# Spreading the VectorE side of the attention-logit bound over the chunk loop of the first projection phase

A Trainium2 kernel in raw Bass, reviewed for correctness before it was run.

## The reference

~~~python
import numpy as np
import jax
import jax.numpy as jnp
def _softmax(x, axis=-1):
    return jax.nn.softmax(x, axis=axis)
def _gelu(x):
    return jax.nn.gelu(x, approximate=True)
def _silu(x):
    return jax.nn.silu(x)
def _sigmoid(x):
    return jax.nn.sigmoid(x)
def _layernorm(x, axis=-1, eps=1e-05):
    m = jnp.mean(x, axis=axis, keepdims=True)
    v = jnp.var(x, axis=axis, keepdims=True)
    return (x - m) / jnp.sqrt(v + eps)
def _scatter_add(tgt, idx, src, axis=0):
    return tgt.at[idx].add(src)
def _segment_sum(src, seg, n):
    return jax.ops.segment_sum(src, seg, n)
kernel_name = 'mk_hybrid_d1_jaxref_r8_d9f480'
def setup_inputs(seed: int=0):
    np.random.seed(seed)
    _w = jnp.asarray
    def _L0_attn_a_setup():
        import jax, jax.numpy as jnp
        import numpy as np
        B, S, D, H = (2, 256, 128, 16)
        HD = D // H
        key = jax.random.key(seed)
        ks = jax.random.split(key, 5)
        scale = 1.0 / np.sqrt(D)
        x = jax.random.normal(ks[0], (B, S, D), dtype=jnp.float32)
        W_Q = jax.random.uniform(ks[1], (D, D), jnp.float32, -scale, scale)
        W_K = jax.random.uniform(ks[2], (D, D), jnp.float32, -scale, scale)
        W_V = jax.random.uniform(ks[3], (D, D), jnp.float32, -scale, scale)
        W_O = jax.random.uniform(ks[4], (D, D), jnp.float32, -scale, scale)
        return {'x': x, 'W_Q': W_Q, 'W_K': W_K, 'W_V': W_V, 'W_O': W_O}
    _L0_attn_a_in = _L0_attn_a_setup()
    def _L0_attn_b_setup():
        import jax, jax.numpy as jnp
        import numpy as np
        HEADS = 16
        ROPE_BASE = 10000.0
        def _rope_tables(T, head_dim, dtype):
            half = head_dim // 2
            inv_freq = 1.0 / ROPE_BASE ** (jnp.arange(0, head_dim, 2, dtype=jnp.float32) / head_dim)
            t = jnp.arange(T, dtype=jnp.float32)
            freqs = t[:, None] * inv_freq[None, :]
            cos = jnp.cos(freqs).astype(dtype)[None, None]
            sin = jnp.sin(freqs).astype(dtype)[None, None]
            return (cos, sin)
        def _apply_rope(x, cos, sin):
            xe, xo = jnp.split(x, 2, axis=-1)
            return jnp.concatenate([xe * cos - xo * sin, xe * sin + xo * cos], axis=-1)
        key = jax.random.key(seed)
        k1, k2, k3 = jax.random.split(key, 3)
        B, T, D = (4, 512, 128)
        x = jax.random.normal(k1, (B, T, D), dtype=jnp.float32)
        w_qkv = jax.random.normal(k2, (3 * D, D), dtype=jnp.float32) * 0.02
        w_out = jax.random.normal(k3, (D, D), dtype=jnp.float32) * 0.02
        return {'x': x, 'w_qkv': w_qkv, 'w_out': w_out}
    _L0_attn_b_in = _L0_attn_b_setup()
    def _L0_ffn_setup():
        import jax, jax.numpy as jnp
        import numpy as np
        DIM = 128
        def _reference_tuple_inner(x, W_r, W_k, W_v, mu_r, mu_k):
            B, T, C = x.shape
            x_prev = jnp.concatenate([jnp.zeros((B, 1, C), x.dtype), x[:, :-1, :]], axis=1)
            xr = mu_r * x + (1.0 - mu_r) * x_prev
            xk = mu_k * x + (1.0 - mu_k) * x_prev
            r = jax.nn.sigmoid(jnp.einsum('btc,dc->btd', xr, W_r))
            k = jnp.einsum('btc,dc->btd', xk, W_k)
            k_act = jnp.square(jax.nn.relu(k))
            out = r * jnp.einsum('btc,dc->btd', k_act, W_v)
            new_state = x[:, -1, :]
            return (out, new_state)
        key = jax.random.key(seed)
        ks = jax.random.split(key, 6)
        B, T, C = (8, 256, DIM)
        x = jax.random.normal(ks[0], (B, T, C), dtype=jnp.float32)
        s = 1.0 / np.sqrt(C)
        W_r = jax.random.uniform(ks[1], (C, C), jnp.float32, -s, s)
        W_k = jax.random.uniform(ks[2], (C, C), jnp.float32, -s, s)
        W_v = jax.random.uniform(ks[3], (C, C), jnp.float32, -s, s)
        mu_r = jax.random.uniform(ks[4], (C,), jnp.float32)
        mu_k = jax.random.uniform(ks[5], (C,), jnp.float32)
        return {'x': x, 'W_r': W_r, 'W_k': W_k, 'W_v': W_v, 'mu_r': mu_r, 'mu_k': mu_k}
    _L0_ffn_in = _L0_ffn_setup()
    _d = {'L0_attn_a_x': _L0_attn_a_in['x'], 'L0_attn_a_W_Q': _L0_attn_a_in['W_Q'], 'L0_attn_a_W_K': _L0_attn_a_in['W_K'], 'L0_attn_a_W_V': _L0_attn_a_in['W_V'], 'L0_attn_a_W_O': _L0_attn_a_in['W_O'], 'L0_attn_b_w_qkv': _L0_attn_b_in['w_qkv'], 'L0_attn_b_w_out': _L0_attn_b_in['w_out'], 'L0_ffn_W_r': _L0_ffn_in['W_r'], 'L0_ffn_W_k': _L0_ffn_in['W_k'], 'L0_ffn_W_v': _L0_ffn_in['W_v'], 'L0_ffn_mu_r': _L0_ffn_in['mu_r'], 'L0_ffn_mu_k': _L0_ffn_in['mu_k']}
    _x0 = _d['L0_attn_a_x']
    _d['L0_attn_a_x'] = jax.random.normal(jax.random.fold_in(jax.random.key(seed), 1), (1, 2048, 128), dtype=_x0.dtype)
    del _x0
    return _d
def reference(L0_attn_a_x, L0_attn_a_W_Q, L0_attn_a_W_K, L0_attn_a_W_V, L0_attn_a_W_O, L0_attn_b_w_qkv, L0_attn_b_w_out, L0_ffn_W_r, L0_ffn_W_k, L0_ffn_W_v, L0_ffn_mu_r, L0_ffn_mu_k):
    def _L0_attn_a_ref(x, W_Q, W_K, W_V, W_O):
        import jax, jax.numpy as jnp
        import numpy as np
        B, S, D, H = (2, 256, 128, 16)
        HD = D // H
        b, s, d = x.shape
        Q = (x @ W_Q.T).reshape(b, s, H, HD).transpose(0, 2, 1, 3)
        K = (x @ W_K.T).reshape(b, s, H, HD).transpose(0, 2, 1, 3)
        V = (x @ W_V.T).reshape(b, s, H, HD).transpose(0, 2, 1, 3)
        attn = jnp.einsum('bhqd,bhkd->bhqk', Q, K) / jnp.sqrt(jnp.float32(HD))
        slopes = 1.0 / (2.0 ** 8) ** ((jnp.arange(H, dtype=jnp.float32) + 1) / H)
        pos = jnp.arange(s)
        rel = jnp.minimum(pos[None, :] - pos[:, None], 0).astype(jnp.float32)
        bias = slopes[:, None, None] * rel[None, :, :]
        causal = pos[None, :] <= pos[:, None]
        attn = jnp.where(causal[None, None], attn + bias[None], -jnp.inf)
        attn = jax.nn.softmax(attn, axis=-1)
        out = jnp.einsum('bhqk,bhkd->bhqd', attn, V)
        out = out.transpose(0, 2, 1, 3).reshape(b, s, d)
        return out @ W_O.T
    def _L0_attn_b_ref(x, w_qkv, w_out):
        import jax, jax.numpy as jnp
        import numpy as np
        HEADS = 16
        ROPE_BASE = 10000.0
        def _rope_tables(T, head_dim, dtype):
            half = head_dim // 2
            inv_freq = 1.0 / ROPE_BASE ** (jnp.arange(0, head_dim, 2, dtype=jnp.float32) / head_dim)
            t = jnp.arange(T, dtype=jnp.float32)
            freqs = t[:, None] * inv_freq[None, :]
            cos = jnp.cos(freqs).astype(dtype)[None, None]
            sin = jnp.sin(freqs).astype(dtype)[None, None]
            return (cos, sin)
        def _apply_rope(x, cos, sin):
            xe, xo = jnp.split(x, 2, axis=-1)
            return jnp.concatenate([xe * cos - xo * sin, xe * sin + xo * cos], axis=-1)
        B, T, D = x.shape
        H = HEADS
        hd = D // H
        scale = hd ** (-0.5)
        qkv = (x @ w_qkv.T).reshape(B, T, 3, H, hd)
        qkv = jnp.transpose(qkv, (2, 0, 3, 1, 4))
        q, k, v = (qkv[0], qkv[1], qkv[2])
        cos, sin = _rope_tables(T, hd, x.dtype)
        q = _apply_rope(q, cos, sin)
        k = _apply_rope(k, cos, sin)
        q_feat = jax.nn.elu(q * scale) + 1.0
        k_feat = jax.nn.elu(k) + 1.0
        kv = jnp.einsum('bhtd,bhtv->bhdv', k_feat, v)
        k_sum = k_feat.sum(axis=2)
        denom = jnp.maximum(jnp.einsum('bhtd,bhd->bht', q_feat, k_sum), 1e-06)
        out = jnp.einsum('bhtd,bhdv->bhtv', q_feat, kv) / denom[..., None]
        out = jnp.transpose(out, (0, 2, 1, 3)).reshape(B, T, D)
        return out @ w_out.T
    def _L0_ffn_ref(x, W_r, W_k, W_v, mu_r, mu_k):
        import jax, jax.numpy as jnp
        import numpy as np
        DIM = 128
        def _reference_tuple_inner(x, W_r, W_k, W_v, mu_r, mu_k):
            B, T, C = x.shape
            x_prev = jnp.concatenate([jnp.zeros((B, 1, C), x.dtype), x[:, :-1, :]], axis=1)
            xr = mu_r * x + (1.0 - mu_r) * x_prev
            xk = mu_k * x + (1.0 - mu_k) * x_prev
            r = jax.nn.sigmoid(jnp.einsum('btc,dc->btd', xr, W_r))
            k = jnp.einsum('btc,dc->btd', xk, W_k)
            k_act = jnp.square(jax.nn.relu(k))
            out = r * jnp.einsum('btc,dc->btd', k_act, W_v)
            new_state = x[:, -1, :]
            return (out, new_state)
        return _reference_tuple_inner(x, W_r, W_k, W_v, mu_r, mu_k)[0]
    x = L0_attn_a_x
    x = x + _L0_attn_a_ref(_layernorm(x, axis=-1), L0_attn_a_W_Q, L0_attn_a_W_K, L0_attn_a_W_V, L0_attn_a_W_O)
    x = x + _L0_ffn_ref(_layernorm(x, axis=-1), L0_ffn_W_r, L0_ffn_W_k, L0_ffn_W_v, L0_ffn_mu_r, L0_ffn_mu_k)
    x = x + _L0_attn_b_ref(_layernorm(x, axis=-1), L0_attn_b_w_qkv, L0_attn_b_w_out)
    x = x + _L0_ffn_ref(_layernorm(x, axis=-1), L0_ffn_W_r, L0_ffn_W_k, L0_ffn_W_v, L0_ffn_mu_r, L0_ffn_mu_k)
    return x
_drawn_inputs = setup_inputs
def setup_inputs(seed=0):
    import zlib
    import numpy as np
    out = dict(_drawn_inputs(seed))
    spreads = {}
    factors = {'L0_attn_b_w_qkv': 8.0, 'L0_attn_b_w_out': 8.0, 'L0_ffn_mu_r': 3.133}
    for name, (base, spread) in spreads.items():
        noise = np.random.default_rng([zlib.crc32(name.encode()), seed]).standard_normal(out[name].shape)
        drawn = base * np.exp(spread * noise) if base else spread * noise
        out[name] = jnp.asarray(drawn.astype(out[name].dtype))
    for name, factor in factors.items():
        out[name] = (out[name] * factor).astype(out[name].dtype)
    return out
~~~

## The kernel before

This version deadlocked:

~~~text
DeadlockException: Deadlock detected!
simulate(): machine quiescent with 31 timeline(s) still parked — deadlock:
  core 0 I-1396: parked on SemWait { wait: SyncWait { sync_type: semaphore, id: 165, ant_name: Some("bound_psum"), wait_mode: sem_ge_imm, wait_value: Some(1), wait_reg: None }, receive_overhead_ns: 7 }
  core 0 I-1398: parked on DeviceAcquire { device: Engine { engine: DVE, component: WAIT_STAGE }, role: OTHER, parts: DeviceParts { mask: 65535, mode: 0 } }
  core 0 I-1400: parked on DeviceAcquire { device: Engine { engine: DVE, component: WAIT_STAGE }, role: OTHER, parts: DeviceParts { mask: 65535, mode: 0 } }
  core 0 I-1402: parked on DeviceAcquire { device: Engine { engine: DVE, component: WAIT_STAGE }, role: OTHER, parts: DeviceParts { mask: 65535, mode: 0 } }
  core 0 I-1404: parked on DeviceAcquire { device: Engine { engine: DVE, component: WAIT_STAGE }, role: OTHER, parts: DeviceParts { mask: 65535, mode: 0 } }
  core 0 I-1405: parked on DeviceAcquire { device: Engine { engine: DVE, component: WAIT_STAGE }, role: OTHER, parts: DeviceParts { mask: 65535, mode: 0 } }
  core 0 I-1406: parked on DeviceAcquire { device: Engine { engine: DVE, component: WAIT_STAGE }, role: OTHER, parts: DeviceParts { mask: 65535, mode: 0 } }
  core 0 I-1407: parked on DeviceAcquire { device: Engine { engine: DVE, component: WAIT_STAGE }, role: OTHER, parts: DeviceParts { mask: 65535, mode: 0 } }
[cut]
~~~

Parts that the change does not touch are left out, as marked.

~~~python
from contextlib import ExitStack
import numpy as np
import concourse.bass as bass
from concourse import mybir
F32 = mybir.dt.float32
BF16 = mybir.dt.bfloat16
F32R = mybir.dt.float32r
I32 = mybir.dt.int32
ALU = mybir.AluOpType
ACT = mybir.ActivationFunctionType
AX = mybir.AxisListType
P = 128
T = 2048
D = 128
H = 16
HD = D // H
TILES = T // P
CH = 512
NCH = T // CH
TPC = CH // P
G = H // 4
PAIRS = H // 2
EPS = 1e-5
HALVES = 2
PROD_ROWS = HALVES * HALVES * HD
POS_ROWS = 4
SHIFT_ROW = PROD_ROWS + POS_ROWS
ROWS = SHIFT_ROW + HALVES
CONST_ROWS = ROWS - PROD_ROWS
SIDE = 64
BOUND = 30.0
V1 = HD + 1
WARM_UP = 2
W_Q, W_K, W_V, W_O, W_R, W_KK, W_VV, W_QKV, W_OUT, MU_R, MU_K = (
    0, 128, 256, 384, 512, 640, 768, 896, 1280, 1408, 1409)
N_W = 1410
W_FIRST = W_O
C_ID, C_SAME, C_TRI, C_BLK, C_HM, C_CQ, C_SQ, C_CK, C_SK = 0, 128, 256, 384, 512, 528, 656, 784, 912
N_C = 1040
C_FIRST = C_TRI
B_ID, B_TRI = 0, 128
N_B = 256
def program(nc, x_in, w_in, c_in, cb_in, krow_in, qrow_in, out):
    with ExitStack() as ctx:
        def sb(name, shape, dt):
            return ctx.enter_context(nc.sbuf_tensor(name, shape, dt))
        def sem(name):
            return ctx.enter_context(nc.semaphore(name))
        ps = ctx.enter_context(nc.psum_tensor("ps", [P, 8, CH], F32))
# ... lines 50 to 53 left out
        o_inv = sb("o_inv", [P, 4 * TPC], F32)
        att = sb("att", [P, (1 + NCH * G) * TPC * 4 * HD], F32)
        w = sb("w", [P, N_W], F32)
        cs = sb("cs", [P, N_C], F32)
        cb = sb("cb", [P, N_B], BF16)
        stats = sb("stats", [P, NCH, TPC, 6], F32)
# ... lines 60 to 64 left out
        neghalf = sb("neghalf", [P, TPC], F32)
        gram = sb("gram", [P, 3, P], F32)
        fourth = sb("fourth", [P, 1], F32)
        largest = sb("largest", [1, 1], F32)
        flag = sb("flag", [1, 1], I32)
        warm = sb("warm", [P, 2], F32)
        negmax = sb("negmax", [P, H * TILES], F32)
# ... lines 72 to 74 left out
        with ExitStack() as rows:
            def row_tensor(name):
                return rows.enter_context(nc.sbuf_tensor(name, [P, PAIRS, CH], F32R))
            qr = [row_tensor(f"qr{n}") for n in range(NCH)]
            kr = [row_tensor(f"kr{n}") for n in range(NCH - 1)]
            with nc.sbuf_tensor("parts_mid", [P, 2, 2, HALVES, CH], F32) as parts_mid:
# ... lines 81 to 98 left out
        kc = nc.dram_tensor("kc", [NCH, 2, CONST_ROWS, PAIRS, CH], F32, kind="Internal").ap()
        qc = nc.dram_tensor("qc", [NCH, 2, CONST_ROWS, PAIRS, CH], F32, kind="Internal").ap()
        ms = nc.dram_tensor("ms", [2, P, HALVES, P], F32, kind="Internal").ap()
# ... lines 102 to 113 left out
        qk_psum, v_psum, hi_ready, parts_ready, v_ready = sems("qk_psum v_psum hi_ready parts_ready v_ready")
        gram_psum, gram_ready, turns_psum, fourth_ready, bound_psum, flag_ready = sems(
            "gram_psum gram_ready turns_psum fourth_ready bound_psum flag_ready")
        g_scores, g_max, g_turned, g_parts, g_stored, g_rows, g_step = sems(
            "g_scores g_max g_turned g_parts g_stored g_rows g_step")
# ... lines 119 to 125 left out
        n_psum, n_ready, nt_psum, nt_ready, y2_psum, y2_added = sems("n_psum n_ready nt_psum nt_ready y2_psum y2_added")
        ident = cs[:, C_ID:C_ID + P]
        block = ctx.enter_context(nc.Block())
        def kbs(c):
# ... lines 130 to 134 left out
        def back(c, n):
            b = score_buffer(c, n)
            here = [n - m for m in range(n) if score_buffer(c, m) == b]
            before = [n + 2 * kbs(i) - m for i in (c, max(c - 1, 0)) for m in range(2 * kbs(i)) if score_buffer(i, m) == b]
            return min(here or before)
        def probs_slot(i):
# ... lines 141 to 151 left out
        def ln_apply(engine, waits, l, n, dst):
            waits.wait_ge(ln_rstd[l], n + 1)
            for j in range(TPC):
                ins = engine.tensor_scalar(dst[:, P * j:P * (j + 1)], x[:, TPC * n + j, :], negmean[:, n, j:j + 1],
                                           rstd[:, n, j:j + 1], ALU.add, ALU.mult)
            ins.then_inc(xh_ready[l] if l != LN1 else ln1_ready[n], 1)
        def each(*stages):
# ... lines 159 to 166 left out
        def but_first(stage):
            return lambda n: stage(n) if n else None
        def trail(first, second):
            for n in range(NCH + 1):
# ... lines 171 to 188 left out
        ROW_LOADS = 16 * 2 * 2 * HALVES * HALVES
        CONST_LOADS = 16 * 2 * 2
        @block.sync
        def _(sp):
# ... lines 193 to 204 left out
            def product_rows(n):
                for m, (dst, order) in enumerate(((qr, (0, 0, 1, 1)), (kr, (0, 1, 0, 1)))):
                    sp.wait_ge(parts_ready, 2 * n + m + 1)
                    for r, i in enumerate(order):
                        for s in range(2):
                            a = SIDE * s + HD * r
                            sp.dma_start(dst[n][a:a + HD, :, :].bitcast(F32),
                                         parts[n][SIDE * s:SIDE * (s + 1), m, i, :]).then_inc(rows_loaded[n], 16)
            load_x(0)
            sp.dma_start(cs[:, 0:C_FIRST], c_in[:, 0:C_FIRST]).then_inc(c_loaded, 16)
            sp.dma_start(w[:, 0:W_FIRST], w_in[:, 0:W_FIRST]).then_inc(w_loaded, 16)
            load_x(1)
# ... lines 217 to 222 left out
            product_rows(0)
            sp.dma_start(cs[:, C_FIRST:N_C], c_in[:, C_FIRST:N_C]).then_inc(c_rest, 16)
            sp.dma_start(w[:, W_FIRST:N_W], w_in[:, W_FIRST:N_W]).then_inc(w_rest, 16)
            sp.dma_start(cb[:, :], cb_in.bitcast(BF16)).then_inc(cb_loaded, 16)
# ... lines 227 to 232 left out
            constant_rows(NCH - 1)
            sp.wait_ge(flag_ready, 1)
            small = sp.value_load(flag[0:1, 0:1], min_val=0, max_val=1)
            with sp.If(small == 0):
                for n in range(NCH):
# ... lines 238 to 240 left out
                sp.wait_ge(g_stored, 16)
                for s in range(2):
                    a = SIDE * s + SHIFT_ROW
                    for n in range(NCH):
                        sp.dma_start(qr[n][a:a + HALVES, :, :].bitcast(F32).rearrange("i j (b q) -> i (j b) q", q=P),
                                     ms[s, 32 * n:32 * (n + 1)].rearrange("p i q -> i p q")).then_inc(g_rows, 16)
            sp.wait_ge(pv_done, 4 + kbs_before(NCH) - 2)
            for n in range(NCH):
                sp.dma_start(x[:, tiles(n), :], xd[:, tiles(n), :]).then_inc(x_again[n], 16)
            od = out.rearrange("(t p) d -> p t d", p=P)
            for n in range(NCH):
                sp.wait_ge(f_added, NCH + n + 1)
                sp.dma_start(od[:, tiles(n), :], x[:, tiles(n), :]).then_inc(stored, 16)
            sp.wait_ge(stored, 16 * NCH)
        @block.gpsimd
        def _(pool):
            nc.gpsimd.memset(neghalf[:], -0.5).then_inc(pool_ready, 1)
            nc.gpsimd.memset(vaug[:], 1.0).then_inc(pool_ready, 1)
            pool.wait_ge(pool_ready, 1)
            def rstd_of(l, n):
                pool.wait_ge(ln_var[l], n + 1)
                nc.gpsimd.tensor_tensor(rstd[:, n], veps[:, n], neghalf[:], ALU.pow).then_inc(ln_rstd[l], 1)
            def shift_of(l, n):
                rstd_of(l, n)
                pool.wait_ge(ln_rstd[l], n + 1)
                nc.gpsimd.tensor_tensor(shift_by[:, n], negmean[:, n], rstd[:, n], ALU.mult).then_inc(ln_shift[l], 1)
            def shift(f, n):
                pool.wait_ge(xt_ready[(LN2, LN4)[f]], n + 1)
                nc.gpsimd.tensor_scalar(prev_r[:, cols(n)], xt_f[:, cols(n)], omu[:, 0:1], 0.0, ALU.mult, ALU.add).then_inc(shifted, 1)
            def turned_qk(n):
                for s, (a, b) in enumerate(((q_rot, q_tmp), (k_rot, k_tmp))):
                    pool.wait_ge((rot_parts_q, rot_parts_k)[s], n + 1)
                    nc.gpsimd.tensor_tensor(a[:, cols(n)], a[:, cols(n)], b[:, cols(n)], ALU.add).then_inc(rot_ready, 1)
            for n in range(NCH):
                rstd_of(LN1, n)
                if n % 2:
                    ln_apply(nc.gpsimd, pool, LN1, n, xh_a[:, cols(n)])
            each(lambda n: shift_of(LN2, n), lambda n: shift(0, n))
            each(lambda n: shift_of(LN3, n))
            for n in range(NCH - 1):
                turned_qk(n)
            each(lambda n: shift_of(LN4, n), lambda n: shift(1, n))
        @block.scalar
        def _(act):
            act.wait_ge(pool_ready, 1)
            nc.scalar.activation(warm[:, 0:1], neghalf[:, 0:1], ACT.Exp).then_inc(exp_done, 3)
            def turned(psum, ready, n, bank, dst):
                act.wait_ge(psum, n + 1)
                nc.scalar.copy(dst, ps[:, bank, :]).then_inc(ready, 1)
            def take_high(n, s):
                act.wait_ge(qk_psum, 2 * n + s + 1)
                nc.scalar.activation(parts[n][:, s, 0, :].bitcast(F32R), ps[:, 4 + 2 * s + n % 2, :], ACT.Copy,
                                     scale=(float(HD) ** -0.5, 1.0)[s]).then_inc(hi_ready, 1)
            def take_values(n):
                act.wait_ge(v_psum, n + 1)
                act.wait_ge(pool_ready, 2)
                nc.scalar.copy(vaug[:, tiles(n), 0:H * V1].rearrange("p t (h v) -> p t h v", h=H)[:, :, :, 0:HD],
                               ps[:, 2 + n % 2, :].rearrange("p (t h v) -> p t h v", t=TPC, h=H)).then_inc(v_ready, 1)
            def take_xt(n):
                turned(xt_psum[LN1], xt_ready[LN1], n, 0, xt_a[:, cols(n)])
            take_xt(0)
            for n in range(NCH):
                take_high(n, 0)
                if n + 1 < NCH:
                    take_xt(n + 1)
                take_high(n, 1)
                take_values(n)
            def exps(c, g):
                k0 = g * kbs(c) + kbs_before(c)
                for i, (kb, w0) in enumerate(key_blocks(c)):
                    slot = probs_slot(i)
                    for u in range(2):
                        n = 2 * i + u
                        if u == 0:
                            act.wait_ge(pv_done, k0 + (i + 1))
                        act.wait_ge(s_done, k0 * 2 + n + 1)
                        b = 2 * score_buffer(c, n)
                        nc.scalar.activation(slot[:, 2 * u:2 * u + 2, w0:CH], ps[:, b:b + 2, w0:CH],
                                             ACT.Exp).then_inc(exp_done, 1)
            for c in range(NCH):
                for g in range(G):
                    exps(c, g)
            def ln_act(l, n):
                act.wait_ge(ln_shift[l], n + 1)
                for j in range(TPC):
                    t = TPC * n + j
                    ins = nc.scalar.activation(xh[:, P * t:P * (t + 1)], x[:, t, :], ACT.Identity,
                                               bias=shift_by[:, n, j:j + 1], scale=rstd[:, n, j:j + 1])
                ins.then_inc(xh_ready[l], 1)
            def load_table(f):
                nc.scalar.activation(warm[:, 0:1], neghalf[:, 0:1], f)
            def relu(f, n):
                act.wait_ge(fk_psum, NCH * f + n + 1)
                nc.scalar.activation(relu_k[:, cols(n)], ps[:, high(n), :], ACT.Relu).then_inc(relu_ready, 1)
            def gate(f, n):
                act.wait_ge(fr_psum, NCH * f + n + 1)
                nc.scalar.activation(gate_r[:, cols(n)], ps[:, low(n), :], ACT.Sigmoid).then_inc(gate_ready, 1)
            def take_v(n):
                act.wait_ge(bv_psum, n + 1)
                nc.scalar.copy(vb[:, tiles(n), 0:D], ps[:, high(n), :].rearrange("p (t d) -> p t d", t=TPC)).then_inc(bv_ready, 1)
            def feature_parts(s, n):
                src, e, r = ((q_rot, q_exp, q_relu), (k_rot, k_exp, k_relu))[s]
                act.wait_ge(*((rot_ready, 2 * n + s + 1) if n < NCH - 1 else (rot_last, s + 1)))
                nc.scalar.activation(e[:, cols(n)], src[:, cols(n)], ACT.Exp).then_inc(feat_act, 1)
                nc.scalar.activation(r[:, cols(n)], src[:, cols(n)], ACT.Relu).then_inc(feat_act, 1)
            def turned_f(f, n):
                l = (LN2, LN4)[f]
                turned(xt_psum[l], xt_ready[l], n, low(n), xt_f[:, 1 + CH * n:1 + CH * (n + 1)])
            def last_gate(n):
                gate(0, n)
                if n == NCH - 1:
                    load_table(ACT.Exp)
            def turned_att(n):
                turned(att_psum, att_ready, n, low(n), att_t[:, cols(n)])
            load_table(ACT.Sigmoid)
            for n in range(NCH - 1):
                turned_att(n)
            ln_act(LN2, 0)
            turned_att(NCH - 1)
            turned_f(0, 0)
            in_turn(but_first(lambda n: ln_act(LN2, n)), but_first(lambda n: turned_f(0, n)), lambda n: relu(0, n), last_gate, None,
                    lambda n: ln_act(LN3, n),
                    lambda n: turned(xt_psum[LN3], xt_ready[LN3], n, low(n), xt_b[:, cols(n)]))
            trail(lambda n: [feature_parts(s, n) for s in range(2)], take_v)
            each(lambda n: turned(qft_psum, qft_ready, n, low(n), qft[:, cols(n)]),
                 lambda n: turned(nt_psum, nt_ready, n, low(n), att_t[:, cols(n)]))
            load_table(ACT.Sigmoid)
            in_turn(lambda n: ln_act(LN4, n), lambda n: turned_f(1, n), lambda n: relu(1, n), lambda n: gate(1, n))
        @block.vector
        def _(dve):
            steps = [0]
            def then(ins):
                steps[0] += 1
                ins.then_inc(dve_step, 1)
                dve.wait_ge(dve_step, steps[0])
            def ln_stats(l, n):
                for j in range(TPC):
                    steps[0] += 1
                    nc.vector.bn_stats(stats[:, n, j, :], x[:, TPC * n + j, :]).then_inc(dve_step, 1)
                for j in range(TPC):
                    dve.wait_ge(dve_step, steps[0] - TPC + 1 + j)
                    ins = nc.vector.bn_aggr(mv[:, n, j, :], stats[:, n, j, :])
                then(ins)
                nc.vector.tensor_scalar(negmean[:, n], mv[:, n, :, 0], -1.0, None, ALU.mult)
                nc.vector.tensor_scalar(veps[:, n], mv[:, n, :, 1], EPS, None, ALU.add).then_inc(ln_var[l], 1)
            def ln1_stats(n):
                dve.wait_ge(x_loaded[n], 16)
                ln_stats(LN1, n)
            def ln1_apply(n):
                if n % 2 == 0:
                    ln_apply(nc.vector, dve, LN1, n, xh_a[:, cols(n)])
            def low_half(n, s):
                dve.wait_ge(hi_ready, 2 * n + s + 1)
                nc.vector.scalar_tensor_tensor(parts[n][:, s, 1, :], ps[:, 4 + 2 * s + n % 2, :], (float(HD) ** -0.5, 1.0)[s],
                                               parts[n][:, s, 0, :], ALU.mult, ALU.subtract).then_inc(parts_ready, 1)
            def bound():
                dve.wait_ge(gram_psum, 1)
                for i in range(2):
                    ins = nc.vector.tensor_tensor(gram[:, i, :], ps[:, 1, P * i:P * (i + 1)], cs[:, C_SAME:C_SAME + P], ALU.mult)
                ins.then_inc(gram_ready, 1)
                dve.wait_ge(turns_psum, 1)
                then(nc.vector.tensor_copy(gram[:, 2, :], ps[:, 1, 0:P]))
                then(nc.vector.tensor_tensor(gram[:, 2, :], ps[:, 1, P:2 * P], gram[:, 2, :], ALU.mult))
                nc.vector.tensor_reduce(fourth[:, :], gram[:, 2, :], AX.X, ALU.add).then_inc(fourth_ready, 1)
                dve.wait_ge(bound_psum, 1)
                then(nc.vector.tensor_reduce(largest[:, :], ps[0:1, 1, 0:P], AX.X, ALU.max))
                nc.vector.tensor_scalar(flag[0:1, 0:1], largest[:, :], (BOUND * float(HD) ** 0.5 / D) ** 4, None,
                                        ALU.is_le).then_inc(flag_ready, 1)
            nc.vector.memset(ot[:], 1.0).then_inc(ot_ready, 1)
            nc.vector.memset(o_inv[:], 1.0).then_inc(o_norm, 1)
            ln1_stats(0)
            ln1_stats(1)
            ln1_apply(0)
            for n in range(NCH):
                low_half(n, 0)
                low_half(n, 1)
                if n + 2 < NCH:
                    ln1_stats(n + 2)
                    ln1_apply(n + 2)
                if n == 0:
                    bound()
            dve.wait_ge(w_rest, 16)
            nc.vector.tensor_scalar(omu[:, :], w[:, MU_R:MU_K + 1], -1.0, 1.0, ALU.mult, ALU.add)
            dve.wait_ge(flag_ready, 1)
            small = dve.value_load(flag[0:1, 0:1], min_val=0, max_val=1)
            with dve.If(small == 0):
                nc.vector.memset(warm[:, 1:2], 0.0).then_inc(g_max, 2)
                for qb in range(TILES):
                    for h in range(H):
                        dve.wait_ge(g_scores, H * qb + h + 1)
                        column = P * (h % 2) + 32 * (qb // TPC) + TPC * (h // 2) + qb % TPC
                        nc.vector.tensor_reduce(negmax[:, column:column + 1],
                                                ps[:, 4 * (h % 2):4 * (h % 2) + 4, :].rearrange("p b n -> p (b n)")[:, 0:(qb + 1) * P],
                                                AX.X, ALU.max, negate=True).then_inc(g_max, 1)
                for a in range(2):
                    dve.wait_ge(g_turned, a + 1)
                    nc.vector.tensor_copy(nmt[:, a, :], ps[:, a, 0:P]).then_inc(g_step, 1)
                    dve.wait_ge(g_step, 2 * a + 1)
                    nc.vector.tensor_copy(nmp[:, a, 0, :].bitcast(F32R), nmt[:, a, :]).then_inc(g_step, 1)
                    dve.wait_ge(g_step, 2 * a + 2)
                    nc.vector.tensor_tensor(nmp[:, a, 1, :], nmt[:, a, :], nmp[:, a, 0, :], ALU.subtract).then_inc(g_parts, 1)
            def normalize(c, g):
                dve.wait_ge(o_turned, G * c + g + 1)
                sums = ps[:, 7, :].rearrange("p (a r) -> p a r", r=32)
                nc.vector.reciprocal(o_inv[:], sums[:, :, HD]).then_inc(o_recip, 1)
                dve.wait_ge(o_recip, G * c + g + 1)
                a = P * (G * c + g)
                nc.vector.tensor_tensor(att[:, a:a + P].rearrange("p (a v) -> p a v", v=HD), sums[:, :, 0:HD],
                                        o_inv[:].unsqueeze(2).broadcast_to([P, 4 * TPC, HD]), ALU.mult).then_inc(o_norm, 1)
            def group(c, g):
                k0 = g * kbs(c) + kbs_before(c)
                for i, (kb, w0) in enumerate(key_blocks(c)):
                    if kb < TPC * c:
                        continue
                    slot = probs_slot(i)[:, :, w0:w0 + P]
                    dve.wait_ge(exp_done, k0 * 2 + (3 + 2 * (i + 1)))
                    nc.vector.tensor_tensor(slot, slot, cs[:, C_TRI:C_TRI + P].unsqueeze(1).broadcast_to([P, 4, P]),
                                            ALU.min).then_inc(mask_done, 1)
                    if masked(c, i) == 3:
                        normalize(c, g)
                dve.wait_ge(pv_done, k0 + (4 + kbs(c)))
                nc.vector.tensor_copy(ot[:], ps[:, 6, :]).then_inc(ot_ready, 1)
            dve.wait_ge(c_rest, 16)
            for c in range(NCH):
                for g in range(G):
                    group(c, g)
            nc.vector.memset(vb[:, :, D:D + 1], 1.0)
            nc.vector.memset(xt_f[:, 0:1], 0.0)
            nc.vector.tensor_scalar(w_mu[:, 0], w[:, W_KK:W_KK + D], w[:, MU_K:MU_K + 1], None, ALU.mult)
            nc.vector.tensor_scalar(w_mu[:, 1], w[:, W_KK:W_KK + D], omu[:, 1:2], None, ALU.mult).then_inc(mu_ready, 1)
            normalize(NCH, 0)
            def add_y(n):
                dve.wait_ge(x_again[n], 16)
                dve.wait_ge(y_psum, n + 1)
                nc.vector.tensor_tensor(x[:, tiles(n), :], ps[:, high(n), :].rearrange("p (t d) -> p t d", t=TPC), x[:, tiles(n), :],
                                        ALU.add).then_inc(y_added, 1)
                dve.wait_ge(y_added, n + 1)
                ln_stats(LN2, n)
            def mix_r(f, n):
                dve.wait_ge(shifted, NCH * f + n + 1)
                nc.vector.scalar_tensor_tensor(mix_rt[:, cols(n)], xt_f[:, 1 + CH * n:1 + CH * (n + 1)], w[:, MU_R:MU_R + 1],
                                               prev_r[:, cols(n)], ALU.mult, ALU.add).then_inc(mixed, 1)
            def k_squared(f, n):
                dve.wait_ge(relu_ready, NCH * f + n + 1)
                nc.vector.scalar_tensor_tensor(kact[:, cols(n)], ps[:, high(n), :], 0.0, relu_k[:, cols(n)],
                                               ALU.max, ALU.mult).then_inc(kact_ready, 1)
            def add_mix(f, n, l):
                dve.wait_ge(gate_ready, NCH * f + n + 1)
                dve.wait_ge(fv_psum, NCH * f + n + 1)
                then(nc.vector.tensor_tensor(gate_r[:, cols(n)], ps[:, high(n), :], gate_r[:, cols(n)], ALU.mult))
                nc.vector.tensor_tensor(x[:, tiles(n), :], x[:, tiles(n), :], gate_r[:, cols(n)].rearrange("p (t d) -> p t d", t=TPC),
                                        ALU.add).then_inc(f_added, 1)
                if l is not None:
                    dve.wait_ge(f_added, NCH * f + n + 1)
                    ln_stats(l, n)
            def rope(s, n):
                rot, tmp_all, bank, c_cos, c_sin = ((q_rot, q_tmp, high(n), C_CQ, C_SQ), (k_rot, k_tmp, low(n), C_CK, C_SK))[s]
                dve.wait_ge((bq_psum, bk_psum)[s], n + 1)
                a = ps[:, bank, :].rearrange("p (t h e) -> p t h e", t=TPC, h=H)
                cos, sin = (cs[:, c0 + HD * TPC * n:c0 + HD * TPC * (n + 1)].rearrange("p (t e) -> p t e", t=TPC).unsqueeze(2)
                            for c0 in (c_cos, c_sin))
                r, tmp = (z[:, cols(n)].rearrange("p (t h e) -> p t h e", t=TPC, h=H) for z in (rot, tmp_all))
                e = HD // 2
                nc.vector.tensor_tensor(r, a, cos.broadcast_to([P, TPC, H, HD]), ALU.mult)
                nc.vector.tensor_tensor(tmp[:, :, :, 0:e], a[:, :, :, e:], sin[:, :, :, 0:e].broadcast_to([P, TPC, H, e]), ALU.mult)
                nc.vector.tensor_tensor(tmp[:, :, :, e:], a[:, :, :, 0:e], sin[:, :, :, e:].broadcast_to([P, TPC, H, e]),
                                        ALU.mult).then_inc((rot_parts_q, rot_parts_k)[s], 1)
                if n == NCH - 1:
                    dve.wait_ge((rot_parts_q, rot_parts_k)[s], NCH)
                    nc.vector.tensor_tensor(rot[:, cols(n)], rot[:, cols(n)], tmp_all[:, cols(n)], ALU.add).then_inc(rot_last, 1)
            def features(n):
                for s, (e, r, feat) in enumerate(((q_exp, q_relu, q_feat), (k_exp, k_relu, k_feat))):
                    dve.wait_ge(feat_act, 4 * n + 2 * s + 2)
                    nc.vector.scalar_tensor_tensor(feat[:, cols(n)], e[:, cols(n)], 1.0, r[:, cols(n)],
                                                   ALU.min, ALU.add).then_inc(feat_ready, 1)
            each(add_y)
            trail(lambda n: (mix_r(0, n), k_squared(0, n)), lambda n: add_mix(0, n, LN3))
            for n in range(NCH + 2):
                if n < NCH:
                    rope(0, n)
                    rope(1, n)
                if n >= 2:
                    features(n - 2)
            dve.wait_ge(kv_psum, 1)
            nc.vector.tensor_tensor(kvb[:, 0:D], ps[:, high(0), 0:D], cs[:, C_BLK:C_BLK + D], ALU.mult)
            nc.vector.tensor_scalar(kvb[:, D:D + H], cs[:, C_HM:C_HM + H], ps[:, high(0), D:D + 1], None, ALU.mult).then_inc(kv_ready, 1)
            def divide(n):
                dve.wait_ge(n_psum, n + 1)
                sums = ps[:, 2 * n:2 * n + 2, :].rearrange("p b (u m) -> p (b u) m", u=2)
                inv = rden[:, TPC * H * n:TPC * H * (n + 1)].rearrange("p (t h) -> p t h", h=H)
                then(nc.vector.tensor_scalar(inv, sums[:, :, D:D + H], 1e-6, None, ALU.max))
                then(nc.vector.reciprocal(inv, inv))
                nc.vector.tensor_tensor(heads_out[:, cols(n)].rearrange("p (t h v) -> p t h v", t=TPC, v=HD),
                                        sums[:, :, 0:D].rearrange("p t (h v) -> p t h v", v=HD),
                                        inv.unsqueeze(3).broadcast_to([P, TPC, H, HD]), ALU.mult).then_inc(n_ready, 1)
            def add_y2(n):
                dve.wait_ge(y2_psum, n + 1)
                nc.vector.tensor_tensor(x[:, tiles(n), :], ps[:, high(n), :].rearrange("p (t d) -> p t d", t=TPC), x[:, tiles(n), :],
                                        ALU.add).then_inc(y2_added, 1)
                dve.wait_ge(y2_added, n + 1)
                ln_stats(LN4, n)
            each(divide,
                 add_y2)
            trail(lambda n: (mix_r(1, n), k_squared(1, n)), lambda n: add_mix(1, n, None))
        @block.tensor
        def _(pe):
            def turn(src, bank, done):
                for j in range(TPC):
                    ins = nc.tensor.transpose(ps[:, bank, P * j:P * (j + 1)], src[:, P * j:P * (j + 1)], ident)
                ins.then_inc(done, 1)
            def natural(bank, src, c0):
                for j in range(TPC):
                    ins = nc.tensor.matmul(ps[:, bank, P * j:P * (j + 1)], src[:, P * j:P * (j + 1)], w[:, c0:c0 + D],
                                           start=True, stop=True)
                return ins
            def turn_ln1(n):
                pe.wait_ge(ln1_ready[n], 1)
                at_least(pe, xt_ready[LN1], n)
                turn(xh_a[:, cols(n)], 0, xt_psum[LN1])
            def query_or_key(n, s):
                pe.wait_ge(xt_ready[LN1], n + 1)
                if n >= 2:
                    pe.wait_ge(parts_ready, 2 * (n - 2) + s + 1)
                nc.tensor.matmul(ps[:, 4 + 2 * s + n % 2, :], w[:, (W_Q, W_K)[s]:(W_Q, W_K)[s] + D], xt_a[:, cols(n)],
                                 start=True, stop=True).then_inc(qk_psum, 1)
            def values(n):
                at_least(pe, v_ready, n - 1)
                natural(2 + n % 2, xt_a[:, cols(n)], W_V).then_inc(v_psum, 1)
            def gram_products():
                for i, c0 in enumerate((W_Q, W_K)):
                    ins = nc.tensor.matmul(ps[:, 1, P * i:P * (i + 1)], w[:, c0:c0 + D], w[:, c0:c0 + D], start=True, stop=True)
                ins.then_inc(gram_psum, 1)
            def fourth_powers():
                pe.wait_ge(gram_ready, 1)
                for i in range(2):
                    ins = nc.tensor.matmul(ps[:, 1, P * i:P * (i + 1)], gram[:, i, :], gram[:, 1 - i, :], start=True, stop=True)
                ins.then_inc(turns_psum, 1)
            def sum_of_heads():
                pe.wait_ge(fourth_ready, 1)
                nc.tensor.matmul(ps[0:1, 1, 0:P], fourth[:, :], cs[:, C_SAME:C_SAME + P], start=True, stop=True).then_inc(bound_psum, 1)
            pe.wait_ge(c_loaded, 16)
            nc.tensor.transpose(ps[:, 7, 0:P], ident, ident).then_inc(pv_done, 4)
# ... lines 583 to 590 left out
            for n in range(NCH):
# ... lines 592 to 598 left out
                if n == 2:
                    sum_of_heads()
            pe.wait_ge(flag_ready, 1)
            small = pe.value_load(flag[0:1, 0:1], min_val=0, max_val=1)
            with pe.If(small == 0):
                pe.wait_ge(v_ready, NCH)
# ... lines 605 to 655 left out
            def group(c, g, nxt):
                for i in range(2, kbs(c)):
# ... lines 658 to 660 left out
                    if i == 2:
                        turn_sums(c, g)
                if nxt is not None and nxt[0] != c:
                    wait_rows(nxt[0])
                for j in range(2):
                    if nxt is not None:
                        score(*nxt, j, 0)
                    weigh(c, g, kbs(c) - 2 + j)
                    if nxt is not None:
                        score(*nxt, j, 1)
            pe.wait_ge(v_ready, NCH)
# ... lines 672 to 676 left out
            for c in range(NCH):
                for g in range(G):
                    group(c, g, (c, g + 1) if g + 1 < G else (c + 1, 0) if c + 1 < NCH else None)
            def stage(ready, free):
                for s, count in (ready, free):
# ... lines 682 to 762 left out
            def mix_rv(f, n):
                mix_r_in(f, n)
                mix_out(f, n)
            in_turn(but_first(turn_ln2), but_first(lambda n: mix_k_in(0, n)), lambda n: mix_rv(0, n), None, None, turn_ln3, lambda n: (q_b(n), k_b(n)))
            each(v_b, lambda n: (turn_q(n), summarize(n)),
                 numerators)
# ... lines 769 to 779 left out
def constants():
# ... lines 781 to 786 left out
    c[:, C_ID:C_ID + P] = np.eye(P)
    k, q = np.arange(P)[:, None], np.arange(P)[None, :]
    c[:, C_TRI:C_TRI + P] = np.where(k <= q, f(3e38), f(0))
    c[:, C_SAME:C_SAME + P] = (k // SIDE == q // SIDE) & (k % PAIRS == q % PAIRS)
    c[:, C_BLK:C_BLK + P] = k // HD == q // HD
    c[:, C_HM:C_HM + H] = k // HD == np.arange(H)[None, :]
    inv = (1.0 / f(10000.0) ** (np.arange(0, HD, 2, dtype=f) / f(HD))).astype(f)
    ang = np.arange(T, dtype=f)[:, None] * inv[None, :]
    cos, sin = np.cos(ang), np.sin(ang)
    cos, sin = np.concatenate([cos, cos], 1), np.concatenate([-sin, sin], 1)
    for base, tab, s in ((C_CQ, cos, HD ** -0.5), (C_SQ, sin, HD ** -0.5), (C_CK, cos, 1.0), (C_SK, sin, 1.0)):
        c[:, base:base + TILES * HD] = (tab * f(s)).reshape(TILES, P, HD).transpose(1, 0, 2).reshape(P, -1)
    cb = np.zeros((P, N_B), f)
    cb[:, B_ID:B_ID + P] = np.eye(P)
# ... lines 801 to 803 left out
    slope_low = slopes - slope_high
    pos, one = np.arange(T, dtype=f)[None, :], np.ones((H, T), f)
    krows = np.stack([one * pos, one * slope_high[:, None], one * pos, one * slope_low[:, None], one, one])
    qrows = np.stack([one * slope_high[:, None], -one * pos, one * slope_low[:, None], -one * pos, 0 * one, 0 * one])
    krows, qrows = (r.reshape(CONST_ROWS, PAIRS, 2, NCH, CH).transpose(3, 2, 0, 1, 4).reshape(NCH, 2 * CONST_ROWS, PAIRS * CH)
                    for r in (krows, qrows))
    return c, bits(cb), np.ascontiguousarray(krows), np.ascontiguousarray(qrows)
def kernel(L0_attn_a_x, L0_attn_a_W_Q, L0_attn_a_W_K, L0_attn_a_W_V, L0_attn_a_W_O, L0_attn_b_w_qkv, L0_attn_b_w_out,
# ... lines 812 to 814 left out
    nc = bacc.Bacc("TRN2", target_bir_lowering=False, num_devices=1)
    w_q, w_k = (np.asarray(m).reshape(PAIRS, 2, HD, D).transpose(1, 2, 0, 3).reshape(D, D) for m in (L0_attn_a_W_Q, L0_attn_a_W_K))
    weights = np.concatenate(
        [np.asarray(m).T for m in (w_q, w_k, L0_attn_a_W_V, L0_attn_a_W_O, L0_ffn_W_r, L0_ffn_W_k,
                                   L0_ffn_W_v, L0_attn_b_w_qkv, L0_attn_b_w_out)]
        + [np.asarray(L0_ffn_mu_r)[:, None], np.asarray(L0_ffn_mu_k)[:, None]], axis=1)
    consts, consts_b, krows, qrows = constants()
    arrays = {
# ... lines 823 to 826 left out
    args = [nc.dram_tensor(name, a.shape, mybir.dt.from_np(a.dtype), kind="ExternalInput").ap() for name, a in arrays.items()]
    out = nc.dram_tensor("out_y", (T, D), F32, kind="ExternalOutput").ap()
# ... lines 829 to 832 left out
~~~

## The change

The kernel bounds the first attention's logits from the Gram matrices of W_Q and W_K, and uses the resulting flag to choose between softmax without a max shift and a slower guarded path. TensorE computes the bound in three stages, interleaved with the per-chunk projections, and VectorE processes each stage's PSUM result. The change cuts VectorE's `bound` into three steps and runs step n after chunk n's `low_half` and LayerNorm work. The small bound products then fit between the projections, and neither engine has to finish the whole bound within one chunk.

~~~diff
--- before.py
+++ after.py
@@ -392,21 +392,24 @@
             def low_half(n, s):
                 dve.wait_ge(hi_ready, 2 * n + s + 1)
                 nc.vector.scalar_tensor_tensor(parts[n][:, s, 1, :], ps[:, 4 + 2 * s + n % 2, :], (float(HD) ** -0.5, 1.0)[s],
                                                parts[n][:, s, 0, :], ALU.mult, ALU.subtract).then_inc(parts_ready, 1)
-            def bound():
-                dve.wait_ge(gram_psum, 1)
-                for i in range(2):
-                    ins = nc.vector.tensor_tensor(gram[:, i, :], ps[:, 1, P * i:P * (i + 1)], cs[:, C_SAME:C_SAME + P], ALU.mult)
-                ins.then_inc(gram_ready, 1)
-                dve.wait_ge(turns_psum, 1)
-                then(nc.vector.tensor_copy(gram[:, 2, :], ps[:, 1, 0:P]))
-                then(nc.vector.tensor_tensor(gram[:, 2, :], ps[:, 1, P:2 * P], gram[:, 2, :], ALU.mult))
-                nc.vector.tensor_reduce(fourth[:, :], gram[:, 2, :], AX.X, ALU.add).then_inc(fourth_ready, 1)
-                dve.wait_ge(bound_psum, 1)
-                then(nc.vector.tensor_reduce(largest[:, :], ps[0:1, 1, 0:P], AX.X, ALU.max))
-                nc.vector.tensor_scalar(flag[0:1, 0:1], largest[:, :], (BOUND * float(HD) ** 0.5 / D) ** 4, None,
-                                        ALU.is_le).then_inc(flag_ready, 1)
+            def bound(step):
+                if step == 0:
+                    dve.wait_ge(gram_psum, 1)
+                    for i in range(2):
+                        ins = nc.vector.tensor_tensor(gram[:, i, :], ps[:, 1, P * i:P * (i + 1)], cs[:, C_SAME:C_SAME + P], ALU.mult)
+                    ins.then_inc(gram_ready, 1)
+                if step == 1:
+                    dve.wait_ge(turns_psum, 1)
+                    then(nc.vector.tensor_copy(gram[:, 2, :], ps[:, 1, 0:P]))
+                    then(nc.vector.tensor_tensor(gram[:, 2, :], ps[:, 1, P:2 * P], gram[:, 2, :], ALU.mult))
+                    nc.vector.tensor_reduce(fourth[:, :], gram[:, 2, :], AX.X, ALU.add).then_inc(fourth_ready, 1)
+                if step == 2:
+                    dve.wait_ge(bound_psum, 1)
+                    then(nc.vector.tensor_reduce(largest[:, :], ps[0:1, 1, 0:P], AX.X, ALU.max))
+                    nc.vector.tensor_scalar(flag[0:1, 0:1], largest[:, :], (BOUND * float(HD) ** 0.5 / D) ** 4, None,
+                                            ALU.is_le).then_inc(flag_ready, 1)
             nc.vector.memset(ot[:], 1.0).then_inc(ot_ready, 1)
             nc.vector.memset(o_inv[:], 1.0).then_inc(o_norm, 1)
             ln1_stats(0)
             ln1_stats(1)
@@ -416,10 +419,10 @@
                 low_half(n, 1)
                 if n + 2 < NCH:
                     ln1_stats(n + 2)
                     ln1_apply(n + 2)
-                if n == 0:
-                    bound()
+                if n < 3:
+                    bound(n)
             dve.wait_ge(w_rest, 16)
             nc.vector.tensor_scalar(omu[:, :], w[:, MU_R:MU_K + 1], -1.0, 1.0, ALU.mult, ALU.add)
             dve.wait_ge(flag_ready, 1)
             small = dve.value_load(flag[0:1, 0:1], min_val=0, max_val=1)
~~~

## The check

The check is the build for the chip, then a run in the instruction-level simulator with its race detector on. The run must end, and the outputs must be finite and agree with the reference within bounds. The ways it can end:

A. it passes
B. a data race: two accesses to the same memory (SBUF, PSUM or DRAM) that nothing orders, a PSUM bank conflict among them
C. a semaphore race: a wait that different increments can meet, or an increment or clear that is not ordered with a wait and can change what the wait sees
D. deadlock or hang: instructions wait on each other for ever, whether the build finds the cycle, the simulator stops, or the run times out
E. NaN or inf turns up in an output or on the way
F. wrong values: finite, but they differ from the reference by more than the check allows
G. a read of memory that was never written or still holds another tile's data, or an access out of bounds
H. the build refuses the kernel: no space, an operand or instruction that the hardware rules do not allow, or a check of the builder such as low-precision accumulation
I. the chip stops the program with an error

## The review, before the run

**Progress, highest risk.** The old version parked on `bound_psum`. VectorE waited for it in trip 0, while TensorE issues `sum_of_heads()` only at `n == 2`. TensorE's loop body is mostly left out. The old log shows VectorE got past `turns_psum` in trip 0, so `gram_products` and `fourth_powers` need nothing from VectorE's later trips. The trace below assumes `turn_ln1(n + 1)` sits between the two `query_or_key` calls, which matches ScalarE's order.

- Trip 0: `low_half(0, *)` needs `hi_ready` 1 and 2. The second follows `take_xt(1)`, which needs Pool's `ln_apply` of chunk 1. VectorE ran `ln1_stats(1)` before the loop, so this resolves. `ln1_stats(2)`, `ln1_apply(2)` and `bound(0)` follow, and `gram_ready` becomes 1.
- Trip 1: `low_half(1, 1)` needs `take_xt(2)`, and chunk 2 was normalised in trip 0. `ln1_stats(3)` comes before `bound(1)`, so Pool can finish chunk 3 whatever step 1 waits for. `fourth_powers` needs only `gram_ready`. `fourth_ready` becomes 1.
- Trip 2: TensorE needs `parts_ready` 1 and 2 for `query_or_key(2, s)` and `ln1_ready[3]` for `turn_ln1(3)`. Both come from earlier trips. `low_half(2, *)` therefore resolves, `sum_of_heads` sees `fourth_ready`, and `bound(2)` sees `bound_psum`.
- Trip 3: `query_or_key(3, s)` needs `parts_ready` 3 and 4, produced in trip 1. The cycle is gone.

**Semaphore counts.** `gram_ready`, `fourth_ready` and `flag_ready` each rise once and are awaited at 1. `NCH` is 4, so `if n < 3: bound(n)` runs each step exactly once. `then` and `ln_stats` share `dve_step` and the Python counter `steps`. Both follow VectorE program order, so moving the steps keeps increments and wait values aligned. The slow branch uses `g_step` and does not disturb the counter.

**PSUM bank 1.** TensorE writes the Gram products and VectorE reads them after `gram_psum`. TensorE overwrites after `gram_ready` and VectorE reads after `turns_psum`. TensorE writes row 0 after `fourth_ready` and VectorE reads after `bound_psum`. In the visible phase code the other work uses banks 0 and 2 to 7, so spreading the steps adds no sharing. No accumulation group stays open in bank 1, so the bank-wide clearing described in the Trainium skill's PSUM page harms nothing.

**Same-engine dependencies.** The copy into `gram[:, 2, :]`, the in-place product and the `largest` reduction each go through `then`. That supplies the semaphore the skill's VectorE page asks for between a write and a dependent read. `C_SAME` lies below `C_FIRST`; TensorE waits `c_loaded` before producing `gram_psum`, so VectorE's read is ordered transitively.

**Flag value.** Masking by head and multiplying `Gq Gk` elementwise by `Gk Gq` gives the trace of (GqGk)² per head. With entry variance 1/384, each G is about I/3, so the trace is near 8/81 × 1.125 = 0.11. The threshold is (30·√8/128)⁴ ≈ 0.193. The flag should be 1, and the slow branches are skipped.

**Least trusted place.** `flag_ready` now fires before `low_half(3, 0)` and `low_half(3, 1)`, which read banks 5 and 7. If attention scores use bank 5, TensorE needs its own wait on `parts_ready` before the first such score. `v_ready` at `NCH` covers only ScalarE's reads, and rows for chunk 0 do not imply chunk 3. The lines after that wait are left out. The old placement raised the flag even earlier, so the surrounding code was already written without relying on it for this ordering. An explicit wait is therefore likely but not visible.

**Unchanged and safe where visible.** Shapes, dtypes and the matmuls are the same and already built. SP's product-row waits precede its flag wait and depend only on `parts_ready`. Masked exponentials that overflow are cut by `ALU.min`.

Chances: A 79%, B 8%, C 2%, D 4%, E 1%, F 4%, G 1%, H 1%, I 0%.

Forecast: A

## The result

The version produced NaN or inf.

~~~text
NonfiniteError: dt.float32@ps_set:[[4096, 128], [1, 1024]]_acted has 3 nonfinite elements, 0.002288818359375%
~~~

## The repair

A later version passed the same check. Against the failing version:

~~~diff
--- before.py
+++ after.py
@@ -23,18 +23,19 @@
 EPS = 1e-5
 HALVES = 2
 PROD_ROWS = HALVES * HALVES * HD
 POS_ROWS = 4
 SHIFT_ROW = PROD_ROWS + POS_ROWS
 ROWS = SHIFT_ROW + HALVES
 CONST_ROWS = ROWS - PROD_ROWS
 SIDE = 64
 BOUND = 30.0
+SHIFT = -32.0
 V1 = HD + 1
 WARM_UP = 2
 W_Q, W_K, W_V, W_O, W_R, W_KK, W_VV, W_QKV, W_OUT, MU_R, MU_K = (
     0, 128, 256, 384, 512, 640, 768, 896, 1280, 1408, 1409)
 N_W = 1410
 W_FIRST = W_O
 C_ID, C_SAME, C_TRI, C_BLK, C_HM, C_CQ, C_SQ, C_CK, C_SK = 0, 128, 256, 384, 512, 528, 656, 784, 912
 N_C = 1040
 C_FIRST = C_TRI
@@ -801,19 +802,19 @@
         c[:, base:base + TILES * HD] = (tab * f(s)).reshape(TILES, P, HD).transpose(1, 0, 2).reshape(P, -1)
     cb = np.zeros((P, N_B), f)
     cb[:, B_ID:B_ID + P] = np.eye(P)
     cb[:, B_TRI:B_TRI + P] = np.where(q > k, -1e30, 0.0)
     slopes = (f(1.0) / f(256.0) ** ((np.arange(H, dtype=f) + f(1)) / f(H))).astype(f)
     slope_high = high(slopes)
     slope_low = slopes - slope_high
     pos, one = np.arange(T, dtype=f)[None, :], np.ones((H, T), f)
     krows = np.stack([one * pos, one * slope_high[:, None], one * pos, one * slope_low[:, None], one, one])
-    qrows = np.stack([one * slope_high[:, None], -one * pos, one * slope_low[:, None], -one * pos, 0 * one, 0 * one])
+    qrows = np.stack([one * slope_high[:, None], -one * pos, one * slope_low[:, None], -one * pos, one * f(SHIFT), 0 * one])
     krows, qrows = (r.reshape(CONST_ROWS, PAIRS, 2, NCH, CH).transpose(3, 2, 0, 1, 4).reshape(NCH, 2 * CONST_ROWS, PAIRS * CH)
                     for r in (krows, qrows))
     return c, bits(cb), np.ascontiguousarray(krows), np.ascontiguousarray(qrows)
 def kernel(L0_attn_a_x, L0_attn_a_W_Q, L0_attn_a_W_K, L0_attn_a_W_V, L0_attn_a_W_O, L0_attn_b_w_qkv, L0_attn_b_w_out,
            L0_ffn_W_r, L0_ffn_W_k, L0_ffn_W_v, L0_ffn_mu_r, L0_ffn_mu_k):
     import concourse.bacc as bacc
     from concourse.bass_utils import run_bass_kernel_spmd
     nc = bacc.Bacc("TRN2", target_bir_lowering=False, num_devices=1)
     w_q, w_k = (np.asarray(m).reshape(PAIRS, 2, HD, D).transpose(1, 2, 0, 3).reshape(D, D) for m in (L0_attn_a_W_Q, L0_attn_a_W_K))
~~~

## Which parts matter

Each of these was run through the same check:

- only the part of the repair at lines 32 to 32 (from `V1 = HD + 1`) of the failing version: produced NaN or inf, as before

## Why

The fault is a float32 overflow in the exponential of masked scores. It lies in lines the diff does not touch.

**Which instruction.** The message names an `_acted` float32 PSUM operand with pattern `[[4096, 128], [1, 1024]]`. A partition pitch of 4096 is 8 banks of 512 in `ps`, and 1024 elements are two whole banks. In the printed ScalarE code, only the `ACT.Exp` in `exps`, reading `ps[:, b:b+2, w0:CH]`, takes two banks. It has that width when `w0` is 0. The share fits too: 3 / (128 × 1024) = 0.00229 %.

**Arithmetic.** The reference clips the bias with `jnp.minimum(pos[None, :] - pos[:, None], 0)`. The kernel builds it as products of constant rows: `one * pos` and `slope_high` in `krows`, against `slope_high` and `-one * pos` in `qrows`. That gives slope × (k − q) with no clip, so a future key gets a positive bias. VectorE applies the causal mask only afterwards, by `ALU.min` with `C_TRI`.

In a 128-wide diagonal block, k − q reaches 127. The largest slope, head 0's, is 256^(−1/16) = 0.7071. The bias is therefore 89.80 at distance 127, 89.10 at 126 and 88.39 at 125. Float32 exp overflows above about 88.72, so the content logit need only exceed −1.08, −0.37 or +0.33 respectively.

The weights give logits a spread of about 1/3. Distances 127, 126 and 125 occur 1, 2 and 3 times per block, so about three overflows are expected, and three were reported. The next head has slope 0.5 and reaches 63.5, far from the limit.

`BOUND = 30.0` limits only the content logits, so the flag says nothing about the bias. On the fast path the shift entries of `qrows` are `0 * one, 0 * one`, so nothing lowers the sum.

**Why it appeared now.** The old version stopped while VectorE waited for `bound_psum`, before `flag_ready`. TensorE waits for `flag_ready` before its attention loop, so the old run never reached these exponentials. The change cured that deadlock and exposed a fault that was already there.

**Repair.** The `qrows` line puts `one * f(SHIFT)` in the first shift row, against a row of ones in `krows`. Every fast-path logit drops by 32, and −32 is exact. The largest exponent is then at most 89.80 + 30 − 32 = 87.80, below 88.72. `normalize` divides by the sum of the same exponentials, so the common factor cancels. A diagonal term is at least e^(−62), about 1e−27, which is still a normal float32. This is a cure: the overflow no longer occurs.

The guarded path overwrites both shift rows with `ms`, so the new constant would not lower the scores that `exps` reads there. That the repair worked therefore points to a flag of 1.

`SHIFT = -32.0` alone was run and failed as before, since nothing then uses it. The `qrows` edit needs that definition and was not run by itself.

**Not settled.** The chunk and the exact three elements are not shown. `key_blocks` and the slope lines are left out of the first listing, though VectorE's mask slice and the reference point to their content.

## On a chip

Probably no harm on a chip: by the code, `ALU.min` with the mask's 0 replaces each overflowed element, and all three lie above the causal diagonal; TensorE's wait for the mask is in lines left out. This rests on the code and on the arithmetic only; how the chip's Exp table and VectorE's min treat such inputs was not run.

## The review in hindsight

The step that went wrong is "Masked exponentials that overflow are cut by `ALU.min`." The review saw that the exponentials could overflow, then closed the point because the final probabilities would be right. The check also rejects inf on the way, and the mask acts after the inf has been produced. E got 1%.

No magnitude was worked out for the masked exponentials, although three facts on the page give it. The reference gives the largest slope, 256^(−1/16); `krows` and `qrows` show an unclipped slope × (k − q); a 128-wide diagonal block allows 127. The product, 89.8, is above 88.72 with typical logits near zero. The review had itself computed that the flag would be 1, which is the path where the shift rows are zero.

The progress trace reached the right conclusion. The deadlock is gone, because the run reached an activation that lies behind the flag. The forecast of the flag is also borne out. The place named as least trusted, bank 5 against `parts_ready`, was not the fault; a later version passed, and its repair touches only the constants.

## What to carry to other kernels

When a change removes a deadlock, the code behind the old stopping point may never have been run, so review it as new, including lines outside the diff. Where a mask is applied after an exponential, compute the largest argument over the masked elements too and compare it with 88.72, because the check rejects an inf on the way even if it is later replaced. A guard on the content logits does not cover a bias added to them. Choose any constant shift so that bias plus bound plus shift stays below the limit and the smallest needed term stays normal.
